# A change to a kernel

A Trainium2 kernel in Tile. Each change is traced through the code before it is run; then its result is given, and at the end why.

## The inputs

From the reference program:

~~~python
kernel_name = 'mk_gnn_preln_d1_gnn_r8_07dfc9'
def setup_inputs(seed: int=0):
    np.random.seed(seed)
    _w = jnp.asarray
    def _rec_inputs():
        import jax
        import jax.numpy as jnp
        _gk = jax.random.key(seed)
        x = -8.776e-05 + 1 * jax.random.normal(jax.random.fold_in(_gk, 1), (2500, 256), jnp.float32)
        src = jax.random.randint(jax.random.fold_in(_gk, 2), (80000,), 0, 2500, jnp.int32)
        dst = jax.random.randint(jax.random.fold_in(_gk, 3), (80000,), 0, 2500, jnp.int32)
        _o = jnp.argsort(dst, stable=True)
        src = src[_o]
        dst = dst[_o]
        return (x, src, dst)
    x, src, dst = _rec_inputs()
    def _L0_gnn_setup():
        import jax, jax.numpy as jnp
        import numpy as np
        N = 2500
        E = 40000
        DIN = 256
        DOUT = 256
        L = 3
        def _edge_conv(x, src, dst, W, b):
            xi = x[dst]
            xj = x[src]
            m = jnp.concatenate([xi, xj - xi], axis=-1) @ W + b
            s = jax.ops.segment_sum(m, dst, num_segments=N)
            cnt = jax.ops.segment_sum(jnp.ones((dst.shape[0],), m.dtype), dst, num_segments=N)
            return s / jnp.maximum(cnt, 1.0)[:, None]
        key = jax.random.key(seed)
        ks = jax.random.split(key, 4 + 2 * L)
        x = jax.random.normal(ks[0], (N, DIN), dtype=jnp.float32)
        edge_index = jax.random.randint(ks[1], (2, E), 0, N, dtype=jnp.int64)
        scale = 0.05
        inp = {'x': x, 'edge_index': edge_index}
        din = DIN
        for l in range(L):
            inp[f'W{l}'] = jax.random.normal(ks[2 + l], (2 * din, DOUT), dtype=jnp.float32) * scale
            inp[f'b{l}'] = jnp.zeros((DOUT,), dtype=jnp.float32)
            din = DOUT
        cat_dim = DIN + L * DOUT
        inp['Wf'] = jax.random.normal(ks[2 + L], (cat_dim, DOUT), dtype=jnp.float32) * scale
        inp['bf'] = jnp.zeros((DOUT,), dtype=jnp.float32)
        return inp
    _L0_gnn_all = _L0_gnn_setup()
    _L0_gnn_in = {k: v for k, v in _L0_gnn_all.items() if k in ('W0', 'b0', 'W1', 'b1', 'W2', 'b2', 'Wf', 'bf')}
    del _L0_gnn_all
    return {'x': x, 'src': src, 'dst': dst, 'L0_gnn_W0': _L0_gnn_in['W0'], 'L0_gnn_b0': _L0_gnn_in['b0'], 'L0_gnn_W1': _L0_gnn_in['W1'], 'L0_gnn_b1': _L0_gnn_in['b1'], 'L0_gnn_W2': _L0_gnn_in['W2'], 'L0_gnn_b2': _L0_gnn_in['b2'], 'L0_gnn_Wf': _L0_gnn_in['Wf'], 'L0_gnn_bf': _L0_gnn_in['bf']}
~~~

## The kernel

This version passes the check below. Parts that the changes do not touch are left out, as marked.

~~~python
from contextlib import ExitStack
import concourse.bass as bass
import concourse.tile as tile
from concourse import mybir
from concourse.masks import make_identity
from concourse._compat import with_exitstack
F32 = mybir.dt.float32
I32 = mybir.dt.int32
AF = mybir.ActivationFunctionType
OP = mybir.AluOpType
PSUM = bass.MemoryType.PSUM
DRAM = bass.MemoryType.DRAM
@with_exitstack
def general(ctx: ExitStack, tc: tile.TileContext, x, src, dst, Ws, bs, Wf, bf, out):
    nc = tc.nc
    P = 128
    N, D = x.shape
    E = src.shape[0]
    NT = (N + P - 1) // P
    NP = NT * P
    LAST = N - (NT - 1) * P
    L = len(Ws)
    DC = D // P
    NCH = E // P
    J = 5
    NB = NCH // J
    EB = J * P
    G = 512
    NG = NP // G
    TG = G // P
    KL = 5
    CELLS = NP * NP
    BIG = 4096.0
    assert E == NCH * P and NCH == NB * J and NP % G == 0 and NT % KL == 0 and EB < BIG
    assert CELLS + EB < 2 ** 24
    const = ctx.enter_context(tc.tile_pool(name="const", bufs=1))
    dram = ctx.enter_context(tc.tile_pool(name="dram", bufs=1, space=DRAM))
    ps_big = ctx.enter_context(tc.tile_pool(name="ps_big", bufs=2, space=PSUM))
    ps_one = ctx.enter_context(tc.tile_pool(name="ps_one", bufs=1, space=PSUM))
    ps_mix = ctx.enter_context(tc.tile_pool(name="ps_mix", bufs=2, space=PSUM))
    work = ctx.enter_context(tc.tile_pool(name="work", bufs=2))
    at = dram.tile([CELLS + EB, 1], F32, name="at")
    build = ctx.enter_context(ExitStack())
    bpool = build.enter_context(tc.tile_pool(name="build", bufs=1))
    bwork = build.enter_context(tc.tile_pool(name="bwork", bufs=3))
    src_i = bpool.tile([P, NCH], I32, name="src_i")
    dst_i = bpool.tile([P, NCH], I32, name="dst_i")
    nc.sync.dma_start(src_i, src.rearrange("(p c) -> p c", p=P))
    nc.scalar.dma_start(dst_i, dst.rearrange("(p c) -> p c", p=P))
    ZW = 5120
    zeros = bpool.tile([P, ZW], F32, name="zeros")
# ... lines 52 to 56 left out
    ident = const.tile([P, P], F32, name="ident")
    make_identity(nc, ident)
    ones = const.tile([P, 1], F32, name="ones")
    nc.vector.memset(ones, 1.0)
    acc = const.tile([P, NT, D], F32, name="acc")
# ... lines 62 to 67 left out
    def row_of(v, name):
        t = const.tile([P, D], F32, name=name)
        nc.scalar.dma_start(t, bass.AP(tensor=v.tensor, offset=v.offset, ap=[[0, P], [1, D]]))
        return t
    wf_sb = const.tile([P, (L + 1) * DC, D], F32, name="wf_sb")
# ... lines 73 to 75 left out
    for l in range(L):
        w = const.tile([P, 2 * DC, D], F32, name=f"w{l}")
# ... lines 78 to 80 left out
    order = bpool.tile([P, EB], I32, name="order")
    nc.gpsimd.iota(order, pattern=[[1, EB]], base=0, channel_multiplier=-1)
    spare_i = bpool.tile([P, J], I32, name="spare_i")
    nc.gpsimd.iota(spare_i, pattern=[[P, J]], base=CELLS, channel_multiplier=1)
    spare = bpool.tile([P, J], F32, name="spare")
    nc.vector.tensor_copy(spare, spare_i)
    weight = bpool.tile([P, J, EB], F32, name="weight")
# ... lines 88 to 90 left out
    key = bpool.tile([P, NCH], F32, name="key")
    nc.vector.scalar_tensor_tensor(key, src_i, float(NP), dst_i, op0=OP.mult, op1=OP.add)
    past = bpool.tile([P, NB, J], F32, name="past")
# ... lines 94 to 97 left out
    def behind(d):
        for o in latest:
            tc.add_manual_dep(d.ins, o.ins.name,
                              mybir.DependencyInfo(mybir.DependencyClass.Sync, mybir.DependencyReason.DATA),
                              reason="the same cells")
    def count_block(b):
        row = ps_big.tile([P, 2, G], F32, name="big").rearrange("p a n -> p (a n)")
# ... lines 105 to 107 left out
        found = bwork.tile([P, J], F32, name="found")
        for j in range(J):
            c = b * J + j
            junk = bwork.tile([P, EB], F32, name="junk", bufs=1)
            nc.vector.scalar_tensor_tensor(junk, row[:, :EB], key[:, c:c + 1], weight[:, j, :],
                                           op0=OP.is_equal, op1=OP.mult, accum_out=found[:, j:j + 1])
        cell = bwork.tile([P, J], F32, name="cell")
        nc.vector.scalar_tensor_tensor(cell, found, BIG, past[:, b, :], op0=OP.is_lt, op1=OP.mult)
        cell_i = bwork.tile([P, J], I32, name="cell_i")
# ... lines 117 to 127 left out
    h = [const.tile([P, NT, D], F32, name=f"h{i}") for i in range(2)]
    hT = const.tile([P, DC, NP], F32, name="hT")
    def take(l, t):
        ht = h[l % 2][:, t, :]
        pt = ps_one.tile([P, DC, P], F32, name="pt")
# ... lines 133 to 135 left out
        pf = ps_one.tile([P, D], F32, name="pf")
# ... lines 137 to 143 left out
    def normalize(t):
        stats = work.tile([P, 6], F32, name="stats")
        nc.vector.bn_stats(stats, acc[:, t, :])
        mv = work.tile([P, 2], F32, name="mv")
        nc.vector.bn_aggr(mv, stats)
        rs = work.tile([P, 1], F32, name="rs")
        nc.vector.tensor_scalar(rs, mv[:, 1:2], 1e-5, None, op0=OP.add)
        nc.scalar.activation(rs, rs, AF.Sqrt)
        nc.vector.reciprocal(rs, rs)
        n = work.tile([P, D], F32, name="n")
        nc.vector.tensor_scalar(n, acc[:, t, :], mv[:, 0:1], rs, op0=OP.subtract, op1=OP.mult)
        nc.scalar.activation(h[0][:, t, :], n, AF.Relu)
        nc.vector.tensor_add(acc[:, t, :], acc[:, t, :], bf_sb)
    wd = [const.tile([P, DC, D], F32, name=f"wd{l}") for l in range(L)]
# ... lines 158 to 167 left out
    stream = ctx.enter_context(tc.tile_pool(name="stream", bufs=4))
    some = const.tile([P, NT], F32, name="some")
    share = const.tile([P, NT], F32, name="share")
    def group(l, g):
        hl, hn = h[l % 2], h[(l + 1) % 2]
        pa = ps_big.tile([P, 2, G], F32, name="big")
        if l == 0:
            total = work.tile([P, G], F32, name="total")
        for q in range(0, NT, KL):
            a = stream.tile([P, KL, G], F32, name="a")
# ... lines 178 to 187 left out
        agg = work.tile([P, DC, G], F32, name="agg")
        nc.vector.tensor_copy(agg[:, 0, :], pa[:, 0, :])
        nc.scalar.copy(agg[:, 1, :], pa[:, 1, :])
        if l == 0:
            pc = ps_one.tile([P, D], F32, name="pf")
# ... lines 193 to 198 left out
        for s in range(TG):
            t = g * TG + s
            pm = ps_mix.tile([P, 2, D], F32, name="pm")
# ... lines 202 to 207 left out
            m = work.tile([P, D], F32, name="m")
# ... lines 209 to 218 left out
    def __init__(self, tc, engine):
        self.tc, self.engine = tc, engine
    def __getattr__(self, name):
        call = getattr(self.engine, name)
        def ordered(*args, **kwargs):
            return self.tc.keep_in_program_order(call(*args, **kwargs))
        return ordered
DONE = object()
def run(it):
    for _ in it:
        pass
def weave(one, n_one, two, n_two):
    i = j = 0
    while one is not None or two is not None:
        if two is None or (one is not None and i * n_two <= j * n_one):
            if next(one, DONE) is DONE:
                one = None
            i += 1
        else:
            if next(two, DONE) is DONE:
                two = None
            j += 1
def chain(*its):
    for it in its:
        yield from it
@with_exitstack
def by_windows(ctx: ExitStack, tc: tile.TileContext, x, src, dst, Ws, bs, Wf, bf, out, missing):
    nc = tc.nc
    PE, DVE, ACT, POOL, SP = nc.tensor, nc.vector, nc.scalar, nc.gpsimd, nc.sync
    DVEo, POOLo, ACTo, SPo = (InOrder(tc, e) for e in (DVE, POOL, ACT, SP))
    P = 128
    N, D = x.shape
    E = src.shape[0]
    NT = (N + P - 1) // P
    NP = NT * P
    LAST = N - (NT - 1) * P
    L = len(Ws)
    DC = D // P
    R = E // P
    W = 6
    CH = 2
    S = 8
    CAP = CH * P
    NW = (N + W - 1) // W
    NV = NW * W
    WG = (NW + P - 1) // P
    NB = NT * W
    BW = 4
    GWS = []
    while sum(GWS) < NW:
        GWS.append(min(84, NW - sum(GWS)))
    G = max(GWS) * W
    NG = len(GWS)
    FAR = 1024.0
    PAD = 96
    assert NP * FAR < 2 ** 24 and W <= S and NT * S <= 256
    MORE = 4 - R % 4
    HR = (R + MORE) // 2
# ... lines 277 to 279 left out
    const = ctx.enter_context(tc.tile_pool(name="const", bufs=1))
    dram = ctx.enter_context(tc.tile_pool(name="wdram", bufs=1, space=DRAM))
    ps_agg = ctx.enter_context(tc.tile_pool(name="ps_agg", bufs=2, space=PSUM))
    ps = ctx.enter_context(tc.tile_pool(name="ps", bufs=4, space=PSUM))
    wpool = ctx.enter_context(tc.tile_pool(name="wpool", bufs=2))
    hot = ctx.enter_context(tc.tile_pool(name="hot", bufs=2))
    def bank():
        return ps.tile([P, 512], F32, name="bank")
    def two_banks():
        return ps_agg.tile([P, DC, 512], F32, name="pa")
    acc = const.tile([P, NT, D], F32, name="acc")
    hT = const.tile([P, DC, NP], F32, name="hT")
    zh = const.tile([P, NT, D], F32R, name="zh")
    zl = const.tile([P, NT, D], F32R, name="zl")
    key_m = const.tile([P, NW, CH, 4], BF16, name="key_m")
    key_n = const.tile([P, NW, CH, 4], BF16, name="key_n")
    away = const.tile([P, WG, CAP], BF16, name="away")
    cnt = const.tile([P, NP], BF16, name="cnt")
    share = const.tile([P, NT], F32, name="share")
    brow = const.tile([P, L, D], F32, name="brow")
    bf_sb = const.tile([P, D], F32, name="bf_sb")
    ident = const.tile([P, P], F32, name="ident")
    ones = const.tile([P, 1], F32, name="ones")
    ones_b = const.tile([1, 1], BF16, name="ones_b")
    ident_b = const.tile([P, P], BF16, name="ident_b")
    iota_m = const.tile([P, P], BF16, name="iota_m")
    iota_n = const.tile([P, NB], BF16, name="iota_n")
    deg = const.tile([P, WG, W], F32, name="deg")
    gsum = const.tile([P, WG, W + 2], F32, name="gsum")
    nc_ = const.tile([P, W + 2], F32, name="nc_")
    deg_b = const.tile([P, WG, W], BF16, name="deg_b")
    lim = const.tile([P, WG], F32, name="lim")
    a_dram = [dram.tile([P, NT, G], F32, name=f"a_dram{g}") for g in range(NG)]
    apools = [ctx.enter_context(tc.tile_pool(name="apool0", bufs=1))]
    pre = ctx.enter_context(ExitStack())
    pp = pre.enter_context(tc.tile_pool(name="pre", bufs=1))
    pw = pre.enter_context(tc.tile_pool(name="prework", bufs=2))
    dst_rows = dst.rearrange("(p c) -> p c", p=P)
    dst_i = pp.tile([P, R], I32, name="dst_i")
    SP.dma_start(dst_i, dst_rows)
    next_i = pp.tile([P, 1], I32, name="next_i")
# ... lines 321 to 323 left out
    def load_x(queue, a, b):
        queue.dma_start(acc[:, a:min(b, NT - 1), :], xr[:, a:min(b, NT - 1), :])
        if b == NT:
            queue.dma_start(acc[:LAST, NT - 1, :], x[(NT - 1) * P:N, :])
    batches = [(0, 2), (2, 6), (6, 8), (8, 14), (14, NT)]
    chunks = [(0, 2), (2, 6), (6, 12), (12, NT)]
    load_x(ACT, *chunks[0])
    load_x(SP, *chunks[1])
    load_x(ACT, *chunks[2])
    ws = [None] * L
    wfs = [None] * (L + 1)
    def load_wb(l, queue=SP):
        ws[l] = wpool.tile([P, DC, D], F32, name="wt"), wpool.tile([P, DC, D], F32, name="wb")
        queue.dma_start(ws[l][1], Ws[l][D:2 * D, :].rearrange("(c p) d -> p c d", p=P))
    def load_wt(l, queue=SP):
        queue.dma_start(ws[l][0], Ws[l][0:D, :].rearrange("(c p) d -> p c d", p=P))
    def load_wf(l, queue=SP):
        wfs[l] = wpool.tile([P, DC, D], F32, name="wf")
        queue.dma_start(wfs[l], Wf[l * D:(l + 1) * D, :].rearrange("(c p) d -> p c d", p=P))
    load_wb(0)
    load_x(SP, *chunks[3])
    lim_i = pp.tile([P, WG], I32, name="lim_i")
    POOLo.iota(lim_i, pattern=[[P * W, WG]], base=0, channel_multiplier=W)
    limr_i = pp.tile([P, WG * P], I32, name="limr_i")
    POOLo.iota(limr_i, pattern=[[W, WG * P]], base=0, channel_multiplier=0)
    row_i = pp.tile([P, MORE], I32, name="row_i")
    POOLo.iota(row_i, pattern=[[0, MORE]], base=-P, channel_multiplier=1)
    make_identity(nc, ident)
    im_i = pp.tile([P, NT * S], I32, name="im_i")
    POOL.iota(im_i, pattern=[[1, NT * S]], base=0, channel_multiplier=0)
    POOL.memset(brow, 0.0)
    nc_i = pp.tile([P, W + 2], I32, name="nc_i")
    POOL.iota(nc_i, pattern=[[-1, W + 2]], base=1, channel_multiplier=0)
    for l in range(L):
        SP.dma_start(brow[PAD:PAD + 1, l, :], bs[l].rearrange("(o d) -> o d", o=1))
    DVE.memset(ones, 1.0)
    DVE.memset(ones_b, 1.0)
    DVE.memset(cnt[:, NV:], 0.0)
    POOL.tensor_copy(ident_b, ident)
    warm = pp.tile([P, 1], F32, name="warm")
    ACT.activation(warm, ones, AF.Sqrt)
    limr = pp.tile([P, WG * P], F32, name="limr")
    first = pp.tile([P, 1], F32, name="first")
    after = pp.tile([P, 1], F32, name="after")
    behind = pp.tile([P, WG * P], F32, name="behind")
    pick = pp.tile([P, WG * P], F32R, name="pick")
    dst_r = pp.tile([P, R + MORE], F32R, name="dst_r")
    base = pp.tile([P, WG], F32, name="base")
    start_f = pp.tile([P, WG], F32, name="start_f")
    start_i = pp.tile([P, WG], I32, name="start_i")
# ... lines 374 to 376 left out
    def pick_rows():
        DVEo.tensor_copy(lim, lim_i)
        DVEo.tensor_copy(limr, limr_i)
        DVEo.memset(after, float(2 ** 20))
        DVEo.tensor_copy(dst_r[:, :MORE], row_i)
        ACTo.copy(dst_r[:, MORE:], dst_i)
        DVEo.tensor_copy(first, dst_i[:, 0:1])
        DVEo.memset(first[0:1], -1.0)
        DVEo.tensor_copy(after[:P - 1], next_i[:P - 1])
        DVEo.tensor_scalar(behind, limr, after, None, op0=OP.is_gt)
        DVEo.scalar_tensor_tensor(pick, limr, first, behind, op0=OP.is_gt, op1=OP.subtract)
    def search(i):
        pr = two_banks()
        for o in range(2):
            PE.matmul(pr[:, o, :HR], pick[:, i * P:(i + 1) * P], dst_r[:, o * HR:(o + 1) * HR], start=True, stop=True)
        junk = pp.tile([P, 2, HR], BF16, name="junk1")
        DVEo.tensor_scalar(junk, pr[:, :, :HR], lim[:, i:i + 1], None, op0=OP.is_lt, op1=OP.add,
                           accum_out=base[:, i:i + 1])
        DVEo.scalar_tensor_tensor(start_f[:, i:i + 1], pr[:, 0, 0:1], float(R), base[:, i:i + 1],
                                  op0=OP.mult, op1=OP.add)
        DVEo.tensor_scalar(start_f[:, i:i + 1], start_f[:, i:i + 1], float(P * R - MORE), 0.0, op0=OP.add, op1=OP.max)
        DVEo.tensor_scalar(start_i[:, i:i + 1], start_f[:, i:i + 1], float(E - CAP), None, op0=OP.min)
    def get_edges(i):
        es = pp.tile([P, CAP], I32, name=f"es{i}")
        ed = pp.tile([P, CAP], I32, name=f"ed{i}")
        for t, of in ((ed, dst_e), (es, src_e)):
            POOLo.indirect_dma_start(
                out=t, out_offset=None, in_=of,
                in_offset=bass.IndirectOffsetOnAxis(ap=start_i[:, i:i + 1], axis=0))
        edges[i] = es, ed
    def keys(i):
        n = min(P, NW - i * P)
        es, ed = edges[i]
        DVE.tensor_scalar(away[:, i, :], ed, lim[:, i:i + 1], None, op0=OP.subtract)
        lo_i = pw.tile([P, CAP], I32, name="lo_i")
        DVE.tensor_scalar(lo_i, es, P - 1, None, op0=OP.bitwise_and)
        km = pw.tile([P, CAP], F32, name="km")
        ACT.copy(km, lo_i)
        hi_i = pw.tile([P, CAP], I32, name="hi_i")
        DVE.tensor_scalar(hi_i, es, ~(P - 1), 4, op0=OP.bitwise_and, op1=OP.logical_shift_right)
        near = pw.tile([P, CAP], F32, name="near")
        DVE.tensor_scalar(near, away[:, i, :], 0.0, float(W - 1), op0=OP.max, op1=OP.min)
        kn = pw.tile([P, CAP], F32, name="kn")
        DVE.scalar_tensor_tensor(kn, near, FAR, hi_i, op0=OP.mult, op1=OP.add)
        DVE.scalar_tensor_tensor(kn, away[:, i, :], 1.0 - FAR, kn, op0=OP.mult, op1=OP.add)
        yield
        pt = bank()
        for q, k in enumerate((km, kn)):
            for j in range(CH):
                PE.transpose(pt[:, q * CAP + j * P:q * CAP + (j + 1) * P], k[:, j * P:(j + 1) * P], ident)
        for q, to in enumerate((key_m, key_n)):
            ACT.copy(to[:, i * P:i * P + n, :, :].rearrange("p n j r -> p j n r"),
                     pt[:, q * CAP:(q + 1) * CAP].rearrange("p (j n) -> p j n", j=CH)[:, :, :n]
                     .unsqueeze(3).to_broadcast([P, CH, n, 4]))
        yield
    def degrees(i):
        for q in range(W + 2):
            junk = hot.tile([P, CAP], BF16, name="junk2")
            ACT.activation(junk, away[:, i, :], AF.Relu, bias=nc_[:, q:q + 1], accum_out=gsum[:, i, q:q + 1])
            if q % 2:
                yield
        DVE.scalar_tensor_tensor(deg[:, i, :], gsum[:, i, 1:W + 1], -2.0, gsum[:, i, 0:W], op0=OP.mult, op1=OP.add)
        DVE.tensor_add(deg[:, i, :], deg[:, i, :], gsum[:, i, 2:W + 2])
        DVE.tensor_copy(deg_b[:, i, :], deg[:, i, :])
        for w0 in range(0, min(P, NW - i * P), P // 2):
            n = min(P // 2, NW - i * P - w0)
            pc = bank()
            for c in range(W):
                PE.matmul(pc[:, :n * W].rearrange("p (w c) -> p w c", c=W)[:, :, c],
                          deg_b[:, i, c:c + 1].to_broadcast([P, P]), ident_b[:, w0:w0 + n], start=True, stop=True)
            ACT.copy(cnt[:, (i * P + w0) * W:(i * P + w0 + n) * W], pc[:, :n * W])
            yield
    def shares():
        cnt_n = bank()
        for t in range(NT):
            PE.matmul(cnt_n[:, t:t + 1], cnt[0:1, t * P:(t + 1) * P], ones_b, start=True, stop=True)
        found = hot.tile([P, 1], F32, name="found")
        DVE.reduce_sum(found, deg.rearrange("p i c -> p (i c)"), axis=mybir.AxisListType.X)
        pf = bank()
        PE.matmul(pf[0:1, 0:1], found, ones, start=True, stop=True)
        DVE.tensor_scalar(missing, pf[0:1, 0:1], float(E), None, op0=OP.not_equal)
        yield
        some = hot.tile([P, NT], F32, name="some")
        DVE.tensor_scalar(share, cnt_n[:, :NT], 1.0, None, op0=OP.max)
        DVE.reciprocal(share, share)
        DVE.tensor_scalar(some, cnt_n[:, :NT], 1.0, None, op0=OP.min)
        DVE.tensor_mul(share, share, some)
        yield
    mv = pp.tile([P, NT, 2], F32, name="mv")
    rs = pp.tile([P, NT], F32, name="rs")
    off = pp.tile([P, NT], F32, name="off")
    def stats(b):
        t0, t1 = batches[b]
        sts = {}
        for t in range(t0, t1 + 1):
            if t < t1:
                sts[t] = pw.tile([P, 6], F32, name="st", bufs=3)
                DVEo.bn_stats(sts[t], acc[:, t, :])
            if t > t0:
                DVEo.bn_aggr(mv[:, t - 1, :], sts[t - 1])
        DVEo.tensor_scalar(rs[:, t0:t1], mv[:, t0:t1, 1], 1e-5, None, op0=OP.add)
        ACT.activation(rs[:, t0:t1], rs[:, t0:t1], AF.Sqrt)
    def scales(b):
        t0, t1 = batches[b]
        DVEo.reciprocal(rs[:, t0:t1], rs[:, t0:t1])
        DVEo.scalar_tensor_tensor(off[:, t0:t1], mv[:, t0:t1, 0], -1.0, rs[:, t0:t1], op0=OP.mult, op1=OP.mult)
    def turn(q):
        pt = two_banks()
        for i in range(2):
            t = 2 * q + i
            h0 = pw.tile([P, D], F32, name="h0")
            if i and q >= 2:
                POOLo.tensor_scalar(h0, acc[:, t, :], rs[:, t:t + 1], off[:, t:t + 1], op0=OP.mult, op1=OP.add)
            else:
                ACT.activation(h0, acc[:, t, :], AF.Identity, bias=off[:, t:t + 1], scale=rs[:, t:t + 1])
            for c in range(DC):
                PE.transpose(pt[:, i, c * P:(c + 1) * P], h0[:, c * P:(c + 1) * P], ident)
        ACT.activation(hT[:, :, 2 * q * P:(2 * q + 2) * P].rearrange("p c (i n) -> p i c n", i=2),
                       pt[:, :, :D].rearrange("p i (c n) -> p i c n", c=DC), AF.Relu)
    def nodes_split(l, t):
        pz = bank()
        for c in range(DC):
            PE.matmul(pz[:, :D], hT[:, c, t * P:(t + 1) * P], ws[l][1][:, c, :],
                      start=(c == 0), stop=(c == DC - 1))
        sc = share[:, t:t + 1]
        if t == NT - 1:
            zf = hot.tile([P, D], F32, name="zf")
            if l:
                DVE.scalar_tensor_tensor(zf, pz[:, :D], sc, brow[:, l, :], op0=OP.mult, op1=OP.add)
            else:
                DVE.tensor_add(zf, pz[:, :D], brow[:, l, :])
            ACT.copy(zh[:, t, :], zf)
            DVE.tensor_sub(zl[:, t, :], zf, zh[:, t, :].bitcast(F32))
        elif l:
            ACT.activation(zh[:, t, :], pz[:, :D], AF.Copy, scale=sc)
            DVE.scalar_tensor_tensor(zl[:, t, :], pz[:, :D], sc, zh[:, t, :].bitcast(F32),
                                     op0=OP.mult, op1=OP.subtract)
    def first_split(t, n):
        pz = bank()
        for i in range(n):
            for c in range(DC):
                PE.matmul(pz[:, i * D:(i + 1) * D], hT[:, c, (t + i) * P:(t + i + 1) * P], ws[0][1][:, c, :],
                          start=(c == 0), stop=(c == DC - 1))
        ACT.copy(zh[:, t:t + n, :], pz[:, :n * D].rearrange("p (i d) -> p i d", i=n))
        DVE.tensor_sub(zl[:, t:t + n, :], pz[:, :n * D].rearrange("p (i d) -> p i d", i=n),
                       zh[:, t:t + n, :].bitcast(F32))
    def first_final(t, n):
        po = bank()
        for i in range(n):
            for c in range(DC):
                PE.matmul(po[:, i * D:(i + 1) * D], hT[:, c, (t + i) * P:(t + i + 1) * P], wfs[0][:, c, :],
                          start=(c == 0), stop=(c == DC - 1))
        ACT.copy(acc[:, t:t + n, :], po[:, :n * D].rearrange("p (i d) -> p i d", i=n))
    def add_x(t):
        n = P if t < NT - 1 else LAST
        xb = hot.tile([P, D], F32, name="zf")
        POOL.dma_start(xb[:n], x[t * P:t * P + n, :])
        POOL.tensor_add(xb[:n], xb[:n], bf_sb[:n])
        POOL.tensor_add(acc[:n, t, :], acc[:n, t, :], xb[:n])
    def final(l, t):
        po = bank()
        for c in range(DC):
            PE.matmul(po[:, :D], hT[:, c, t * P:(t + 1) * P], wfs[l][:, c, :],
                      start=(c == 0), stop=(c == DC - 1))
        DVE.scalar_tensor_tensor(acc[:, t, :], po[:, :D], share[:, t:t + 1], acc[:, t, :], op0=OP.mult, op1=OP.add)
        if l == L:
            n = P if t < NT - 1 else LAST
            SP.dma_start(out[t * P:t * P + n, :], acc[:n, t, :])
    def group_of(g):
        return sum(GWS[:g]) * W, GWS[g] * W
    def touched(g):
        c0, n = group_of(g)
        return [t for t in range(NT) if (t + 1) * P > c0 and t * P < c0 + n]
    def new_a(g):
        return apools[g % 2].tile([P, NT, G], F32R, name="a")
    def build(g, a, DVE=DVE):
        c0, n = group_of(g)
        w0, nw = sum(GWS[:g]), GWS[g]
        for s in range(0, nw, BW):
            nb = min(BW, nw - s)
            ws_ = slice(w0 + s, w0 + s + nb)
            one_m = hot.tile([P, BW * CH, P], BF16, name="one_m")
            one_n = hot.tile([P, BW * CH, NB], BF16, name="one_n")
            k = nb * CH
            for one, iota, keys_, m in ((one_m, iota_m, key_m, P), (one_n, iota_n, key_n, NB)):
                DVE.tensor_tensor(
                    one[:, :k, :].rearrange("p k (m r) -> p k m r", r=4),
                    iota.rearrange("p (m r) -> p m r", r=4).unsqueeze(1).to_broadcast([P, k, m // 4, 4]),
                    keys_[:, ws_, :, :].rearrange("p w j r -> p (w j) r").unsqueeze(2).to_broadcast([P, k, m // 4, 4]),
                    op=OP.is_equal)
            pb = bank()
            for w in range(nb):
                for j in range(CH):
                    PE.matmul(pb[:, w * NB:(w + 1) * NB], one_m[:, w * CH + j, :], one_n[:, w * CH + j, :],
                              start=(j == 0), stop=(j == CH - 1))
            ACT.copy(
                a[:, :, s * W:(s + nb) * W].rearrange("p t (w c) -> p t w c", c=W),
                pb[:, :nb * NB].rearrange("p (w t c) -> p t w c", w=nb, c=W))
            yield
    def finish(g, a):
        c0, n = group_of(g)
        POOL.tensor_copy(a[PAD:PAD + 1, NT - 1, :n], cnt[PAD:PAD + 1, c0:c0 + n])
        SP.dma_start(a_dram[g][:, :, :n], a[:, :, :n].bitcast(F32))
        yield
    def load_a(g):
        a = new_a(g)
        n = group_of(g)[1]
        SP.dma_start(a[:, :, :n].bitcast(F32), a_dram[g][:, :, :n])
        return a
    def by_count(g):
        c0, n = group_of(g)
        for o in range(DC):
            DVEo.tensor_mul(hT[:, o, c0:c0 + n], hT[:, o, c0:c0 + n], cnt[:, c0:c0 + n])
    def layer(l, g, a, between=()):
        c0, n = group_of(g)
        pa = two_banks()
        for k in range(NT):
            for o in range(DC):
                for z in (zh, zl):
                    PE.matmul(pa[:, o, :n], z[:, k, o * P:(o + 1) * P], a[:, k, :n],
                              start=(k == 0 and z is zh), stop=False)
            yield
            if k == NT // 2:
                yield from between
        for o in range(DC):
            for c in range(DC):
                PE.matmul(pa[:, o, :n], ws[l][0][:, c, o * P:(o + 1) * P], hT[:, c, c0:c0 + n],
                          start=False, stop=(c == DC - 1))
        yield
        ACT.activation(hT[:, :, c0:c0 + n], pa[:, :, :n], AF.Relu)
    pick_rows()
    stats(0)
    search(0)
    get_edges(0)
    stats(1)
    scales(0)
    turn(0)
    DVEo.tensor_copy(iota_m, im_i[:, :P])
    DVEo.tensor_copy(iota_n.rearrange("p (t c) -> p t c", c=W), im_i.rearrange("p (t c) -> p t c", c=S)[:, :, :W])
    DVEo.tensor_copy(nc_, nc_i)
    stats(2)
    scales(1)
    turn(1)
    load_wt(0, ACTo)
    load_wf(0, ACTo)
    turn(2)
    first_split(0, 2)
    stats(3)
    scales(2)
    run(keys(0))
    turn(3)
    first_split(2, 2)
    for i in range(1, WG):
        search(i)
    scales(3)
    stats(4)
    turn(4)
    first_split(4, 2)
    scales(4)
    def rest_of_nodes():
        for q in range(5, NT // 2):
            turn(q)
            if q == 6:
                for i in range(1, WG):
                    get_edges(i)
            yield
            first_split(2 * q - 4, 2)
            yield
        first_split(NT - 4, 2)
        yield
        first_split(NT - 2, 1)
        nodes_split(0, NT - 1)
        yield
        for t in range(0, NT, 2):
            first_final(t, 2)
            yield
    def more_edges():
        for i in range(1, WG):
            yield from keys(i)
    def counted(g):
        by_count(g)
        yield
    def later_loads():
        load_wb(1, SPo)
        load_wt(1, SPo)
        load_wf(1, SPo)
        SPo.dma_start(bf_sb, bass.AP(tensor=bf.tensor, offset=bf.offset, ap=[[0, P], [1, D]]))
        yield
    a = new_a(0)
    weave(build(0, a), 21, rest_of_nodes(), 22)
    DVEo.tensor_sub(ws[0][0], ws[0][0], ws[0][1])
    run(more_edges())
    pre.close()
    apools.append(ctx.enter_context(tc.tile_pool(name="apool1", bufs=1)))
    held = None
    for g in range(NG):
        if g + 1 < NG:
            a1 = new_a(g + 1)
            one = chain(build(g + 1, a1, DVEo), finish(g + 1, a1))
            if g == 0:
                one = chain(degrees(0), finish(0, a), later_loads(), degrees(1), one)
            elif g < 3:
                one = chain(degrees(g + 1), one)
            weave(one, 28 if g < 3 else 22, layer(0, g, a, counted(g)), 22)
            held, a = a, a1
        else:
            weave(shares(), 2, layer(0, g, a, counted(g)), 22)
    DVEo.tensor_sub(ws[1][0], ws[1][0], ws[1][1])
    tiles = {NG - 1: a, NG - 2: held}
    for l in range(1, L):
# ... lines 687 to 711 left out
def gnn_kernel(tc: tile.TileContext, x, src, dst, Ws, bs, Wf, bf, out):
    nc = tc.nc
    with tc.tile_pool(name="flag", bufs=1) as flag:
        missing = flag.tile([1, 1], I32, name="missing")
        by_windows(tc, x, src, dst, Ws, bs, Wf, bf, out, missing)
        again = nc.values_load(missing, min_val=0, max_val=1)
        with tc.If(again > 0):
            general(tc, x, src, dst, Ws, bs, Wf, bf, out)
_LAYERS = 3
_INS = ["x", "src", "dst"] + [f"L0_gnn_{n}{l}" for l in range(_LAYERS) for n in "Wb"] + ["L0_gnn_Wf", "L0_gnn_bf"]
def kernel(**inputs):
# ... lines 723 to 729 left out
    for name in _INS:
        a = _np.ascontiguousarray(inputs[name])
        arrays[f"in_{name}_dram"] = a
        aps[name] = nc.dram_tensor(f"in_{name}_dram", a.shape, _mybir.dt.from_np(a.dtype), kind="ExternalInput").ap()
    shape = tuple(inputs["x"].shape)
    out = nc.dram_tensor("out_0_dram", shape, _mybir.dt.float32, kind="ExternalOutput").ap()
# ... lines 736 to 742 left out
~~~

## The check

Each version is built for the chip and then run in the instruction-level simulator with its race detector on. The run must end, and the outputs must be finite and agree with the reference within bounds. A version can fail by a data race, a semaphore race, a deadlock, NaN or inf, wrong values, a read of memory that it has not written, or a refusal by the build. The simulator fills memory that was never written with NaN and refuses most reads of bytes that still belong to an earlier tile. Tile gives a tile its slot at its first write; tiles of one tag take their slots in the order in which the code first writes them, while other ready work may be reordered; a deadlock over slots is found when the kernel is built. The race detector takes semaphore waits and drains, with what follows from them, as order. Queue order serves between TensorE's matmuls and transposes, except in the row-tile case below; on another engine it does not order a compute instruction's write after an earlier compute instruction's read, whatever the distance. It also counts as data races, when nothing orders them, two engines on one PSUM bank and 32-partition quadrant, reads included; two matmuls from different row tiles of one tiling mode into one bank and quadrant; and two Pool instructions in which different Q7 cores both read or both write the same 16 partitions, the cores being counted from each operand's start partition. A wait on an engine's compute instruction covers its earlier compute instructions. Most reads of SBUF or PSUM bytes last written under another tensor's name are refused, padding included.

## Change 1, to the kernel above

~~~diff
--- before.py
+++ after.py
@@ -245,7 +245,7 @@
 def by_windows(ctx: ExitStack, tc: tile.TileContext, x, src, dst, Ws, bs, Wf, bf, out, missing):
     nc = tc.nc
     PE, DVE, ACT, POOL, SP = nc.tensor, nc.vector, nc.scalar, nc.gpsimd, nc.sync
-    DVEo, POOLo, ACTo, SPo = (InOrder(tc, e) for e in (DVE, POOL, ACT, SP))
+    PEo, DVEo, POOLo, ACTo, SPo = (InOrder(tc, e) for e in (PE, DVE, POOL, ACT, SP))
     P = 128
     N, D = x.shape
     E = src.shape[0]
@@ -325,7 +325,7 @@
         queue.dma_start(acc[:, a:min(b, NT - 1), :], xr[:, a:min(b, NT - 1), :])
         if b == NT:
             queue.dma_start(acc[:LAST, NT - 1, :], x[(NT - 1) * P:N, :])
-    batches = [(0, 2), (2, 6), (6, 8), (8, 14), (14, NT)]
+    batches = [(0, 2), (2, 6), (6, 10), (10, 14), (14, NT)]
     chunks = [(0, 2), (2, 6), (6, 12), (12, NT)]
     load_x(ACT, *chunks[0])
     load_x(SP, *chunks[1])
@@ -361,7 +361,13 @@
     DVE.memset(cnt[:, NV:], 0.0)
     POOL.tensor_copy(ident_b, ident)
     warm = pp.tile([P, 1], F32, name="warm")
-    ACT.activation(warm, ones, AF.Sqrt)
+    ACTo.activation(warm, ones, AF.Sqrt)
+    idle = pp.tile([P, 512], BF16, name="idle")
+    DVE.memset(idle, 0.0)
+    def keep_warm(n):
+        pi = bank()
+        for _ in range(n):
+            PEo.matmul(pi, idle[:, :P], idle, start=True, stop=True)
     limr = pp.tile([P, WG * P], F32, name="limr")
     first = pp.tile([P, 1], F32, name="first")
     after = pp.tile([P, 1], F32, name="after")
@@ -385,10 +391,13 @@
         DVEo.tensor_copy(after[:P - 1], next_i[:P - 1])
         DVEo.tensor_scalar(behind, limr, after, None, op0=OP.is_gt)
         DVEo.scalar_tensor_tensor(pick, limr, first, behind, op0=OP.is_gt, op1=OP.subtract)
+    picked = [None] * WG
+    def picks(i):
+        pr = picked[i] = two_banks()
+        for o in range(2):
+            PEo.matmul(pr[:, o, :HR], pick[:, i * P:(i + 1) * P], dst_r[:, o * HR:(o + 1) * HR], start=True, stop=True)
     def search(i):
-        pr = two_banks()
-        for o in range(2):
-            PE.matmul(pr[:, o, :HR], pick[:, i * P:(i + 1) * P], dst_r[:, o * HR:(o + 1) * HR], start=True, stop=True)
+        pr = picked[i]
         junk = pp.tile([P, 2, HR], BF16, name="junk1")
         DVEo.tensor_scalar(junk, pr[:, :, :HR], lim[:, i:i + 1], None, op0=OP.is_lt, op1=OP.add,
                            accum_out=base[:, i:i + 1])
@@ -407,60 +416,60 @@
     def keys(i):
         n = min(P, NW - i * P)
         es, ed = edges[i]
-        DVE.tensor_scalar(away[:, i, :], ed, lim[:, i:i + 1], None, op0=OP.subtract)
+        DVEo.tensor_scalar(away[:, i, :], ed, lim[:, i:i + 1], None, op0=OP.subtract)
         lo_i = pw.tile([P, CAP], I32, name="lo_i")
-        DVE.tensor_scalar(lo_i, es, P - 1, None, op0=OP.bitwise_and)
+        DVEo.tensor_scalar(lo_i, es, P - 1, None, op0=OP.bitwise_and)
         km = pw.tile([P, CAP], F32, name="km")
-        ACT.copy(km, lo_i)
+        ACTo.copy(km, lo_i)
         hi_i = pw.tile([P, CAP], I32, name="hi_i")
-        DVE.tensor_scalar(hi_i, es, ~(P - 1), 4, op0=OP.bitwise_and, op1=OP.logical_shift_right)
+        DVEo.tensor_scalar(hi_i, es, ~(P - 1), 4, op0=OP.bitwise_and, op1=OP.logical_shift_right)
         near = pw.tile([P, CAP], F32, name="near")
-        DVE.tensor_scalar(near, away[:, i, :], 0.0, float(W - 1), op0=OP.max, op1=OP.min)
+        DVEo.tensor_scalar(near, away[:, i, :], 0.0, float(W - 1), op0=OP.max, op1=OP.min)
         kn = pw.tile([P, CAP], F32, name="kn")
-        DVE.scalar_tensor_tensor(kn, near, FAR, hi_i, op0=OP.mult, op1=OP.add)
-        DVE.scalar_tensor_tensor(kn, away[:, i, :], 1.0 - FAR, kn, op0=OP.mult, op1=OP.add)
+        DVEo.scalar_tensor_tensor(kn, near, FAR, hi_i, op0=OP.mult, op1=OP.add)
+        DVEo.scalar_tensor_tensor(kn, away[:, i, :], 1.0 - FAR, kn, op0=OP.mult, op1=OP.add)
         yield
         pt = bank()
         for q, k in enumerate((km, kn)):
             for j in range(CH):
-                PE.transpose(pt[:, q * CAP + j * P:q * CAP + (j + 1) * P], k[:, j * P:(j + 1) * P], ident)
+                PEo.transpose(pt[:, q * CAP + j * P:q * CAP + (j + 1) * P], k[:, j * P:(j + 1) * P], ident)
         for q, to in enumerate((key_m, key_n)):
-            ACT.copy(to[:, i * P:i * P + n, :, :].rearrange("p n j r -> p j n r"),
+            ACTo.copy(to[:, i * P:i * P + n, :, :].rearrange("p n j r -> p j n r"),
                      pt[:, q * CAP:(q + 1) * CAP].rearrange("p (j n) -> p j n", j=CH)[:, :, :n]
                      .unsqueeze(3).to_broadcast([P, CH, n, 4]))
         yield
     def degrees(i):
         for q in range(W + 2):
             junk = hot.tile([P, CAP], BF16, name="junk2")
-            ACT.activation(junk, away[:, i, :], AF.Relu, bias=nc_[:, q:q + 1], accum_out=gsum[:, i, q:q + 1])
+            ACTo.activation(junk, away[:, i, :], AF.Relu, bias=nc_[:, q:q + 1], accum_out=gsum[:, i, q:q + 1])
             if q % 2:
                 yield
-        DVE.scalar_tensor_tensor(deg[:, i, :], gsum[:, i, 1:W + 1], -2.0, gsum[:, i, 0:W], op0=OP.mult, op1=OP.add)
-        DVE.tensor_add(deg[:, i, :], deg[:, i, :], gsum[:, i, 2:W + 2])
-        DVE.tensor_copy(deg_b[:, i, :], deg[:, i, :])
+        DVEo.scalar_tensor_tensor(deg[:, i, :], gsum[:, i, 1:W + 1], -2.0, gsum[:, i, 0:W], op0=OP.mult, op1=OP.add)
+        DVEo.tensor_add(deg[:, i, :], deg[:, i, :], gsum[:, i, 2:W + 2])
+        DVEo.tensor_copy(deg_b[:, i, :], deg[:, i, :])
         for w0 in range(0, min(P, NW - i * P), P // 2):
             n = min(P // 2, NW - i * P - w0)
             pc = bank()
             for c in range(W):
-                PE.matmul(pc[:, :n * W].rearrange("p (w c) -> p w c", c=W)[:, :, c],
+                PEo.matmul(pc[:, :n * W].rearrange("p (w c) -> p w c", c=W)[:, :, c],
                           deg_b[:, i, c:c + 1].to_broadcast([P, P]), ident_b[:, w0:w0 + n], start=True, stop=True)
-            ACT.copy(cnt[:, (i * P + w0) * W:(i * P + w0 + n) * W], pc[:, :n * W])
+            ACTo.copy(cnt[:, (i * P + w0) * W:(i * P + w0 + n) * W], pc[:, :n * W])
             yield
     def shares():
         cnt_n = bank()
         for t in range(NT):
-            PE.matmul(cnt_n[:, t:t + 1], cnt[0:1, t * P:(t + 1) * P], ones_b, start=True, stop=True)
+            PEo.matmul(cnt_n[:, t:t + 1], cnt[0:1, t * P:(t + 1) * P], ones_b, start=True, stop=True)
         found = hot.tile([P, 1], F32, name="found")
-        DVE.reduce_sum(found, deg.rearrange("p i c -> p (i c)"), axis=mybir.AxisListType.X)
+        DVEo.reduce_sum(found, deg.rearrange("p i c -> p (i c)"), axis=mybir.AxisListType.X)
         pf = bank()
-        PE.matmul(pf[0:1, 0:1], found, ones, start=True, stop=True)
-        DVE.tensor_scalar(missing, pf[0:1, 0:1], float(E), None, op0=OP.not_equal)
+        PEo.matmul(pf[0:1, 0:1], found, ones, start=True, stop=True)
+        DVEo.tensor_scalar(missing, pf[0:1, 0:1], float(E), None, op0=OP.not_equal)
         yield
         some = hot.tile([P, NT], F32, name="some")
-        DVE.tensor_scalar(share, cnt_n[:, :NT], 1.0, None, op0=OP.max)
-        DVE.reciprocal(share, share)
-        DVE.tensor_scalar(some, cnt_n[:, :NT], 1.0, None, op0=OP.min)
-        DVE.tensor_mul(share, share, some)
+        DVEo.tensor_scalar(share, cnt_n[:, :NT], 1.0, None, op0=OP.max)
+        DVEo.reciprocal(share, share)
+        DVEo.tensor_scalar(some, cnt_n[:, :NT], 1.0, None, op0=OP.min)
+        DVEo.tensor_mul(share, share, some)
         yield
     mv = pp.tile([P, NT, 2], F32, name="mv")
     rs = pp.tile([P, NT], F32, name="rs")
@@ -475,24 +484,46 @@
             if t > t0:
                 DVEo.bn_aggr(mv[:, t - 1, :], sts[t - 1])
         DVEo.tensor_scalar(rs[:, t0:t1], mv[:, t0:t1, 1], 1e-5, None, op0=OP.add)
-        ACT.activation(rs[:, t0:t1], rs[:, t0:t1], AF.Sqrt)
+        ACTo.activation(rs[:, t0:t1], rs[:, t0:t1], AF.Sqrt)
     def scales(b):
         t0, t1 = batches[b]
         DVEo.reciprocal(rs[:, t0:t1], rs[:, t0:t1])
         DVEo.scalar_tensor_tensor(off[:, t0:t1], mv[:, t0:t1, 0], -1.0, rs[:, t0:t1], op0=OP.mult, op1=OP.mult)
+    def normalize(q, pool=True):
+        for t in (2 * q, 2 * q + 1):
+            h = acc[:, t, :]
+            if pool and t % 2:
+                POOLo.tensor_scalar(h, h, rs[:, t:t + 1], off[:, t:t + 1], op0=OP.mult, op1=OP.add)
+            else:
+                ACTo.activation(h, h, AF.Identity, bias=off[:, t:t + 1], scale=rs[:, t:t + 1])
     def turn(q):
         pt = two_banks()
         for i in range(2):
+            for c in range(DC):
+                PEo.transpose(pt[:, i, c * P:(c + 1) * P], acc[:, 2 * q + i, c * P:(c + 1) * P], ident)
+        ACTo.activation(hT[:, :, 2 * q * P:(2 * q + 2) * P].rearrange("p c (i n) -> p i c n", i=2),
+                        pt[:, :, :D].rearrange("p i (c n) -> p i c n", c=DC), AF.Relu)
+    def product(q, w):
+        pz = bank()
+        for i in range(2):
             t = 2 * q + i
-            h0 = pw.tile([P, D], F32, name="h0")
-            if i and q >= 2:
-                POOLo.tensor_scalar(h0, acc[:, t, :], rs[:, t:t + 1], off[:, t:t + 1], op0=OP.mult, op1=OP.add)
-            else:
-                ACT.activation(h0, acc[:, t, :], AF.Identity, bias=off[:, t:t + 1], scale=rs[:, t:t + 1])
             for c in range(DC):
-                PE.transpose(pt[:, i, c * P:(c + 1) * P], h0[:, c * P:(c + 1) * P], ident)
-        ACT.activation(hT[:, :, 2 * q * P:(2 * q + 2) * P].rearrange("p c (i n) -> p i c n", i=2),
-                       pt[:, :, :D].rearrange("p i (c n) -> p i c n", c=DC), AF.Relu)
+                PEo.matmul(pz[:, i * D:(i + 1) * D], hT[:, c, t * P:(t + 1) * P], w[:, c, :],
+                           start=(c == 0), stop=(c == DC - 1))
+        return pz[:, :DC * D].rearrange("p (i d) -> p i d", i=2)
+    def first_split(q, pz):
+        n = 2 if q < NT // 2 - 1 else 1
+        t = 2 * q
+        ACTo.copy(zh[:, t:t + n, :], pz[:, :n, :])
+        if n == 1:
+            zf = hot.tile([P, D], F32, name="zf")
+            DVEo.tensor_add(zf, pz[:, 1, :], brow[:, 0, :])
+            ACTo.copy(zh[:, t + 1, :], zf)
+        DVEo.tensor_sub(zl[:, t:t + n, :], pz[:, :n, :], zh[:, t:t + n, :].bitcast(F32))
+        if n == 1:
+            DVEo.tensor_sub(zl[:, t + 1, :], zf, zh[:, t + 1, :].bitcast(F32))
+    def first_final(q, po):
+        ACTo.copy(acc[:, 2 * q:2 * q + 2, :], po)
     def nodes_split(l, t):
         pz = bank()
         for c in range(DC):
@@ -501,32 +532,13 @@
         sc = share[:, t:t + 1]
         if t == NT - 1:
             zf = hot.tile([P, D], F32, name="zf")
-            if l:
-                DVE.scalar_tensor_tensor(zf, pz[:, :D], sc, brow[:, l, :], op0=OP.mult, op1=OP.add)
-            else:
-                DVE.tensor_add(zf, pz[:, :D], brow[:, l, :])
+            DVE.scalar_tensor_tensor(zf, pz[:, :D], sc, brow[:, l, :], op0=OP.mult, op1=OP.add)
             ACT.copy(zh[:, t, :], zf)
             DVE.tensor_sub(zl[:, t, :], zf, zh[:, t, :].bitcast(F32))
-        elif l:
+        else:
             ACT.activation(zh[:, t, :], pz[:, :D], AF.Copy, scale=sc)
             DVE.scalar_tensor_tensor(zl[:, t, :], pz[:, :D], sc, zh[:, t, :].bitcast(F32),
                                      op0=OP.mult, op1=OP.subtract)
-    def first_split(t, n):
-        pz = bank()
-        for i in range(n):
-            for c in range(DC):
-                PE.matmul(pz[:, i * D:(i + 1) * D], hT[:, c, (t + i) * P:(t + i + 1) * P], ws[0][1][:, c, :],
-                          start=(c == 0), stop=(c == DC - 1))
-        ACT.copy(zh[:, t:t + n, :], pz[:, :n * D].rearrange("p (i d) -> p i d", i=n))
-        DVE.tensor_sub(zl[:, t:t + n, :], pz[:, :n * D].rearrange("p (i d) -> p i d", i=n),
-                       zh[:, t:t + n, :].bitcast(F32))
-    def first_final(t, n):
-        po = bank()
-        for i in range(n):
-            for c in range(DC):
-                PE.matmul(po[:, i * D:(i + 1) * D], hT[:, c, (t + i) * P:(t + i + 1) * P], wfs[0][:, c, :],
-                          start=(c == 0), stop=(c == DC - 1))
-        ACT.copy(acc[:, t:t + n, :], po[:, :n * D].rearrange("p (i d) -> p i d", i=n))
     def add_x(t):
         n = P if t < NT - 1 else LAST
         xb = hot.tile([P, D], F32, name="zf")
@@ -549,7 +561,7 @@
         return [t for t in range(NT) if (t + 1) * P > c0 and t * P < c0 + n]
     def new_a(g):
         return apools[g % 2].tile([P, NT, G], F32R, name="a")
-    def build(g, a, DVE=DVE):
+    def build(g, a):
         c0, n = group_of(g)
         w0, nw = sum(GWS[:g]), GWS[g]
         for s in range(0, nw, BW):
@@ -559,7 +571,7 @@
             one_n = hot.tile([P, BW * CH, NB], BF16, name="one_n")
             k = nb * CH
             for one, iota, keys_, m in ((one_m, iota_m, key_m, P), (one_n, iota_n, key_n, NB)):
-                DVE.tensor_tensor(
+                DVEo.tensor_tensor(
                     one[:, :k, :].rearrange("p k (m r) -> p k m r", r=4),
                     iota.rearrange("p (m r) -> p m r", r=4).unsqueeze(1).to_broadcast([P, k, m // 4, 4]),
                     keys_[:, ws_, :, :].rearrange("p w j r -> p (w j) r").unsqueeze(2).to_broadcast([P, k, m // 4, 4]),
@@ -567,15 +579,15 @@
             pb = bank()
             for w in range(nb):
                 for j in range(CH):
-                    PE.matmul(pb[:, w * NB:(w + 1) * NB], one_m[:, w * CH + j, :], one_n[:, w * CH + j, :],
+                    PEo.matmul(pb[:, w * NB:(w + 1) * NB], one_m[:, w * CH + j, :], one_n[:, w * CH + j, :],
                               start=(j == 0), stop=(j == CH - 1))
-            ACT.copy(
+            ACTo.copy(
                 a[:, :, s * W:(s + nb) * W].rearrange("p t (w c) -> p t w c", c=W),
                 pb[:, :nb * NB].rearrange("p (w t c) -> p t w c", w=nb, c=W))
             yield
     def finish(g, a):
         c0, n = group_of(g)
-        POOL.tensor_copy(a[PAD:PAD + 1, NT - 1, :n], cnt[PAD:PAD + 1, c0:c0 + n])
+        POOLo.tensor_copy(a[PAD:PAD + 1, NT - 1, :n], cnt[PAD:PAD + 1, c0:c0 + n])
         SP.dma_start(a_dram[g][:, :, :n], a[:, :, :n].bitcast(F32))
         yield
     def load_a(g):
@@ -587,7 +599,7 @@
         c0, n = group_of(g)
         for o in range(DC):
             DVEo.tensor_mul(hT[:, o, c0:c0 + n], hT[:, o, c0:c0 + n], cnt[:, c0:c0 + n])
-    def layer(l, g, a, between=()):
+    def layer(l, g, a, between=(), PE=PE, ACT=ACT):
         c0, n = group_of(g)
         pa = two_banks()
         for k in range(NT):
@@ -604,83 +616,104 @@
                           start=False, stop=(c == DC - 1))
         yield
         ACT.activation(hT[:, :, c0:c0 + n], pa[:, :, :n], AF.Relu)
+    keep_warm(8)
     pick_rows()
+    picks(0)
     stats(0)
     search(0)
     get_edges(0)
+    keep_warm(6)
+    scales(0)
+    normalize(0, False)
     stats(1)
-    scales(0)
     turn(0)
+    scales(1)
+    normalize(1, False)
+    normalize(2)
     DVEo.tensor_copy(iota_m, im_i[:, :P])
     DVEo.tensor_copy(iota_n.rearrange("p (t c) -> p t c", c=W), im_i.rearrange("p (t c) -> p t c", c=S)[:, :, :W])
     DVEo.tensor_copy(nc_, nc_i)
     stats(2)
-    scales(1)
     turn(1)
+    scales(2)
+    normalize(3)
     load_wt(0, ACTo)
     load_wf(0, ACTo)
-    turn(2)
-    first_split(0, 2)
-    stats(3)
-    scales(2)
-    run(keys(0))
-    turn(3)
-    first_split(2, 2)
-    for i in range(1, WG):
-        search(i)
-    scales(3)
-    stats(4)
-    turn(4)
-    first_split(4, 2)
-    scales(4)
-    def rest_of_nodes():
-        for q in range(5, NT // 2):
-            turn(q)
-            if q == 6:
-                for i in range(1, WG):
-                    get_edges(i)
-            yield
-            first_split(2 * q - 4, 2)
-            yield
-        first_split(NT - 4, 2)
-        yield
-        first_split(NT - 2, 1)
-        nodes_split(0, NT - 1)
-        yield
-        for t in range(0, NT, 2):
-            first_final(t, 2)
-            yield
-    def more_edges():
-        for i in range(1, WG):
-            yield from keys(i)
-    def counted(g):
-        by_count(g)
-        yield
+    a = new_a(0)
+    first_build = build(0, a)
+    key = chain(*(keys(i) for i in range(WG)))
+    pz = {}
+    def later(r):
+        if r == 2:
+            stats(3)
+        elif r == 3:
+            next(key)
+            stats(4)
+        elif r == 4:
+            next(key)
+        if r >= 5:
+            next(first_build)
+    def more(r):
+        if 6 <= r < 6 + WG - 1:
+            picks(r - 5)
+        if r >= 6:
+            next(first_build)
+        if 6 <= r < 6 + WG - 1:
+            search(r - 5)
+            get_edges(r - 5)
+    Q = NT // 2
+    for r in range(2, Q + 3):
+        if r in (3, 5):
+            scales(3 if r == 3 else 4)
+        if r + 2 < Q:
+            normalize(r + 2)
+        if r >= 3:
+            first_split(r - 3, pz.pop(r - 3))
+        if r < Q:
+            turn(r)
+        later(r)
+        if r - 2 < Q:
+            pz[r - 2] = product(r - 2, ws[0][1])
+        more(r)
+    DVEo.tensor_sub(ws[0][0], ws[0][0], ws[0][1])
+    count = degrees(0)
+    for q in range(Q + 1):
+        if q < Q:
+            pz[q] = product(q, wfs[0])
+        next(first_build, None)
+        if q:
+            first_final(q - 1, pz.pop(q - 1))
+        next(key, None)
+        next(count, None)
+    run(chain(first_build, key, count))
+    pre.close()
+    apools.append(ctx.enter_context(tc.tile_pool(name="apool1", bufs=1)))
     def later_loads():
         load_wb(1, SPo)
         load_wt(1, SPo)
         load_wf(1, SPo)
         SPo.dma_start(bf_sb, bass.AP(tensor=bf.tensor, offset=bf.offset, ap=[[0, P], [1, D]]))
         yield
-    a = new_a(0)
-    weave(build(0, a), 21, rest_of_nodes(), 22)
-    DVEo.tensor_sub(ws[0][0], ws[0][0], ws[0][1])
-    run(more_edges())
-    pre.close()
-    apools.append(ctx.enter_context(tc.tile_pool(name="apool1", bufs=1)))
+    def counted(g):
+        by_count(g)
+        yield
     held = None
+    run(finish(0, a))
     for g in range(NG):
+        this = layer(0, g, a, counted(g), PEo, ACTo)
         if g + 1 < NG:
             a1 = new_a(g + 1)
-            one = chain(build(g + 1, a1, DVEo), finish(g + 1, a1))
+            one = build(g + 1, a1)
+            next(one)
+            next(one)
             if g == 0:
-                one = chain(degrees(0), finish(0, a), later_loads(), degrees(1), one)
+                one = chain(later_loads(), degrees(1), one)
             elif g < 3:
                 one = chain(degrees(g + 1), one)
-            weave(one, 28 if g < 3 else 22, layer(0, g, a, counted(g)), 22)
+            weave(chain(one, finish(g + 1, a1)), 27 if g < 3 else 20, this, 22)
             held, a = a, a1
         else:
-            weave(shares(), 2, layer(0, g, a, counted(g)), 22)
+            weave(shares(), 2, this, 22)
     DVEo.tensor_sub(ws[1][0], ws[1][0], ws[1][1])
     tiles = {NG - 1: a, NG - 2: held}
     for l in range(1, L):
~~~

### Trace

1. The hunks, in order.
- `PEo` joins the `InOrder` wrappers.
- `batches[2]` and `[3]` become (6,10) and (10,14).
- `warm` goes on ACTo. A new bf16 tile `idle` [P,512] is added, and `keep_warm`, which uses tag `bank`.
- `search` is split into `picks` (PE, tag `pa`) and `search` (DVE).
- `keys`, `degrees`, `shares`, `build` and part of `finish` move to ordered engines. `build` loses its `DVE` argument.
- `normalize` works in place on `acc`. `h0` is gone, and `turn` transposes `acc`.
- `product`, `first_split` and `first_final` are rewritten per pair. `nodes_split` loses its l=0 branch.
- `layer` gains `PE`/`ACT` parameters.
- The driver is re-sequenced: rounds r=2..Q+2, `degrees(0)` and all of `keys` before `pre.close()`, `finish(0,a)` before the group loop, and two build steps before each `layer(0, g)` with g + 1 < NG.

2. Numbers. NT=20, LAST=68, R=625, MORE=3, HR=314, NW=417, WG=4, NB=120, GWS=84,84,84,84,81, G=504, NG=5, Q=10.

3. `idle` and `keep_warm`. Is `idle` written before it is read? `DVE.memset(idle, 0.0)` covers all 512 columns, and the matmul's read makes a tracked dependency. The operands are SBUF bf16 [128,128] and [128,512]; the output is 512 fp32, one 2 KiB bank, which the Trainium skill gives as the limit for one matmul. `pi` is never read. Its 8 writes all come from TensorE with `start=True`, so nothing stale is used, and the next tile of the slot follows them. Space: `idle` adds 1 KiB to `pre`, while two `h0` buffers of 1 KiB leave `prework`, a net saving.

4. Is `acc` normalized before its raw values are measured, or transposed before it is normalized?
- Batch 0 (tiles 0,1): `stats(0)`, `scales(0)`, `normalize(0, False)`, `turn(0)`.
- Batch 1 (2..5): `stats(1)`, `scales(1)`, `normalize(1, False)`, `normalize(2)`.
- Batch 2 (6..9): `stats(2)`, `scales(2)`, `normalize(3)`; then r=2 runs `normalize(4)` on tiles 8,9. The new boundary (6,10) is exactly what this needs; with (6,8) it would fail.
- r=2: `later` runs `stats(3)`. r=3: `scales(3)`, then `normalize(5)` on tiles 10,11. r=4: `normalize(6)` on 12,13.
- r=3: `later` runs `stats(4)`. r=5: `scales(4)`, then `normalize(7)` on 14,15. r=7: `normalize(9)` on 18,19.
Every `turn(r)` follows its `normalize(r)`, which ran two rounds earlier. The in-place access is elementwise on identical addresses; Pool operands are SBUF starting at partition 0, so the cores keep their native partitions.

5. Does anybody still need raw x in `acc`? `first_final` overwrites `acc[:, 2q:2q+2, :]`, and `add_x` fetches x again from DRAM with `POOL.dma_start(xb[:n], x[...])`. The padded rows of tile 19 were read by `bn_stats` and the normalization before this change as well; their initialization is in lines left out and unaltered. Writes by `first_final` come after all transposes, as tracked write-after-read.

6. Pairs through `product` and `first_split`. r=2 makes pz[0]; r=3 pops 0 and makes 1; r=7 pops 4 and makes 5; r=11 pops 8 and makes 9; r=12 pops 9. `turn(r-2)` has filled hT by then. For q=9, n=1: `zh[:,18]` comes from `pz[:, :1]`, `zf` from `pz[:,1]` plus `brow[:,0]`, then `zh[:,19]`, and `zl` takes both remainders. That is the former `nodes_split(0, 19)` arithmetic. ACT and DVE both read one bank; the tracker orders same-bank pairs, so no collision.

7. Generator counts. Could a bare `next(first_build)` meet StopIteration? `build(0)` yields 84/4=21 times. `later` calls it at r=5..12 (8) and `more` at r=6..12 (7): 15. The later loop uses a default and makes up to 11 calls. `key` takes its first step at r=3 and its transposes at r=4, so `key_m` for windows 0..127 exists before the first build step at r=5, which reads 0..3. `picks`/`search`/`get_edges` for 1,2,3 run at r=6,7,8. `keys(1)` first runs at q=0 of the final loop, when `edges[1]` is set. Six steps remain, with 11 calls. `next(one)` twice on builds of 21 yields is safe.

8. Slot cycles now that PE, ACT and DVE are all ordered. Since each engine follows program order, a deadlock needs a tile whose release lies after a first write that needs its slot. Tag `bank` has 4 slots: in round r the writes are pb, pz(r-2), pb; pz(r-2) is freed by `first_split` at the top of r+1, before the next pb. In the last loop pz[q], pz[q-1] and a pb coexist: 3. Tag `pa` has 2: `picks(i)` for i=1,2,3 is released by `search(i)` in the same `more`, with only one build step between; `turn` frees its own. Pool runs `get_edges(1)` at r=6 before its half of `normalize(8)`... r+2 at r=6 is 8, which is traced before `more(6)`; only `normalize(9)` follows. The search that this gather awaits needs PE work already issued. No cycle.

9. `pre.close()`. Does anything read the closed pools later? `degrees` reads `away`, `nc_`, `gsum`, `deg`, `deg_b`, `ident_b` and writes `cnt`, all const; `build` reads const keys and iotas. `idle`, `rs`, `off` and `pick` have their last uses before it. All of `keys` is drained by `run(chain(first_build, key, count))`.

10. `cnt` before its readers. `degrees(0)` writes columns 0..767, drained before `finish(0,a)` reads 0..503. Group 1 (504..1007) needs `degrees(1)` (768..1535), chained before `finish(1)`. Group 2 (1008..1511): `degrees(2)` has run as well. Group 3 (1512..2015): columns up to 2303 exist. Group 4 ends at 2501: `degrees(3)` ran at g=2. `by_count(g)` falls inside layer g, with its columns ready. The last columns 2502..2559 come from the memset.

11. Early build steps. At g=1 `a1` is `apool0`, the slot of group 0. Its readers are layer 0's matmuls, all traced, and `finish(0)`'s DMA, which depends on an earlier Pool copy. The first ACT copy waits on those, and none depends on it. At g=0 the new `apool1` takes the freed `pre` space once its accesses end.

12. Weights. `tensor_sub(ws[0][0], ...)` needs `load_wt(0)`, traced before the rounds; `product` with `wfs[0]` needs `load_wf(0)`, also there. `later_loads` takes second slots of 2-deep tags. Lines 687 to 711 are left out, so whether they call `build` with a third argument is not visible; no printed line does.

13. PEo wrapping matmul and transpose results relies on `keep_in_program_order`, whose body is not printed; it already wraps ACT, DVE, Pool and DMA results. Within `layer`, build matmuls interleave with the open groups in `pa`, but in other banks, so `start=True` there clears no bits of `pa`, as the Trainium skill's page on PSUM limits that to one bank.

14. Weighing. No fault was found. The riskiest new access is the in-place overwrite of `acc`, closed by the batch boundary (6,10) with `stats(2)` and `scales(2)` ahead of `normalize(4)`, and by `add_x` rereading x. The residual risk is in unseen lines and in slot order at build time. The forecast is a pass.

Verdict before the run: it passes the check (chance of passing: 82 in 100).

### Result

The version passed the check.

## Why change 1 passed

A near version read memory that it had not written, or went out of bounds:

~~~text
RuntimeError: Attempt to read data for sbuf tensor off_162 (id: 51) accessed memory that's uninitialized
~~~

From that version to this one:

~~~diff
--- before.py
+++ after.py
@@ -649,10 +649,7 @@
         elif r == 3:
             next(key)
-            scales(3)
+            stats(4)
         elif r == 4:
             next(key)
-            stats(4)
-        elif r == 5:
-            scales(4)
         if r >= 5:
             next(first_build)
@@ -667,5 +664,7 @@
     Q = NT // 2
     for r in range(2, Q + 3):
-        if 4 <= r + 2 < Q:
+        if r in (3, 5):
+            scales(3 if r == 3 else 4)
+        if r + 2 < Q:
             normalize(r + 2)
         if r >= 3:
~~~

The pass rests on the order of `stats`, `scales` and `normalize` in the rounds. `normalize` reads `off[:, t:t + 1]` and `rs[:, t:t + 1]`. Only `scales(b)` writes `off`, for its own batch's tiles alone.

Batch 3 is (10, 14). At r=2, `stats(3)` runs in `later`. At r=3 the loop first calls `scales(3)`, then `normalize(5)` on tiles 10 and 11. Batch 4 is (14, 20): `stats(4)` runs in `later` at r=3 and `scales(4)` at the top of r=5, ahead of `normalize(7)` on tiles 14 and 15. The line that keeps this right is `scales(3 if r == 3 else 4)`, placed above `normalize(r + 2)`.

The near version called `scales(3)` inside `later(3)`, below `normalize(5)`. Columns 10 and 11 of `off` were then read before any write, which matches the message "sbuf tensor off_162" and "uninitialized". The message does not name the reading instruction; `normalize(5)` is likely, being the first such read in the code's order. `rs` was by then written by `stats(3)`, though it held the root and not yet its reciprocal. `scales(4)` in `later(5)` would likewise have followed `normalize(7)`; not run separately.

The rule is the simulator's: most reads of bytes that nothing has written before are refused.

On a chip. No chip run of this version is shown, and a pass in the simulator leaves that open.

The trace in hindsight. The forecast was right. Step 4 decided it: it lists "r=3: `scales(3)`, then `normalize(5)`" and "r=5: `scales(4)`, then `normalize(7)`", the order that the near version breaks. Its summary is false in one place: "which ran two rounds earlier" holds for r=4 to 9; `normalize(2)` and `normalize(3)` stand before the loop. The order still holds.

The counts recompute: 8 + 7 = 15 early build steps, six remaining key steps, 21 yields. Step 3's "Its 8 writes" fits the first `keep_warm` call only; the second makes 6. Step 8's opening clause that `get_edges(1)` runs before the Pool half of `normalize(8)` is false, and the same sentence corrects it. Step 14 credits the boundary (6,10) and `scales(2)`, though the near version's fault lay at `scales(3)`, which step 4 had covered.

Steps 5, 12 and 13 rested partly on lines left out or an unprinted body. The pass settles their doubts and step 14's doubt over slot order for the build and simulator only.

To carry over. When a loop is re-sequenced into software-pipelined rounds, check for each batch that the call writing its per-tile scalars stands above the first call reading them in that same round, tracing the rounds where a new batch starts.
